# A change to a kernel

A Trainium2 kernel in raw Bass. Each change is traced through the code before it is run; then its result is given, and at the end why.

## The inputs

From the reference program:

~~~python
kernel_name = 'mk_conv_seq_d2_conv_nchw512_66f062'
~~~

The reference program's inputs, by name, type and shape:

~~~text
x: float32 [8, 512, 32, 32]
L0_conv_gn_w: float32 [512]
L0_conv_gn_b: float32 [512]
L0_conv_qkv_w: float32 [1536, 512]
L0_conv_qkv_b: float32 [1536]
L0_conv_proj_w: float32 [512, 512]
L0_conv_proj_b: float32 [512]
L1_conv_w_qkv: float32 [512, 1536]
L1_conv_b_qkv: float32 [1536]
L1_conv_w_proj: float32 [512, 512]
L1_conv_b_proj: float32 [512]
~~~

## The kernel

This version passes the check below. Parts that the changes do not touch are left out, as marked.

~~~python
from contextlib import ExitStack
import concourse.bass as bass
from concourse import mybir
F32 = mybir.dt.float32
F32R = mybir.dt.float32r
ALU = mybir.AluOpType
ACT = mybir.ActivationFunctionType
AX_X = mybir.AxisListType.X
P = 128
LAYERS = 2
HEADS = 8
BANK = 512
GROUPS = 32
# ... lines 14 to 20 stand in the diff
    between, after = [None] * SLOTS, [None] * SLOTS
    for u in range(SLOTS):
        if u % 4 == 3:
            between[u] = ("pv", 0, u // 4)
        if u % 4 == 0:
            between[u] = ("pv", 1, (u // 4 - 1) % 4)
    after[0], between[1] = ("vt", 0), ("vt", 1)
# ... lines 28 to 51 stand in the diff
    PAIRS = HEADS // 2
    D = C // HEADS
    SCALE = float(D) ** -0.5
    HALF = T // 2
    NC8 = T // P
    TURNS = LAYERS * IMAGES
    assert D == 64 and KC == 4 and PAIRS == 4 and HALF == BANK and NC8 * 2 == SLOTS
    with ExitStack() as ctx:
        def sb(name, shape, dt=F32):
# ... lines 61 to 72 stand in the diff
        klo = sb("k_lo", [P, 2, 2, T], F32R)
        vt = sb("v_channels", [P, T])
        vst = sb("v_pixels", [P, NC8, 4, D], F32R)
        probs = [sb(f"probs{i}", [P, T]) for i in range(4)]
        pt = [sb(f"probs_t{n}", [P, 2, NC8, 256], F32R) for n in ("hi", "lo")]
        o_half = sb("o_half", [P, 256])
        o_sum = sb("o_sum", [P, BANK])
        o_hi = sb("o_hi", [P, BANK], F32R)
# ... lines 81 to 83 left out
        bias = sb("bias", [P, LAYERS * PAIRS, 3])
        gnw = sb("gnw", [P, LAYERS, KC])
        gnb = sb("gnb", [P, LAYERS, KC])
# ... lines 87 to 93 stand in the diff
        cvar = sb("cvar", [P, KC])
        rstd = sb("rstd", [P, KC])
        power = sb("power", [P, KC])
        coef_a0 = sb("coef_a0", [P, KC])
        coef_a = sb("coef_a", [P, KC])
        coef_b = sb("coef_b", [P, KC])
# ... lines 100 to 102 left out
        ps_s = [ctx.enter_context(nc.psum_tensor(f"ps_scores{i}", [P, T], F32)) for i in range(2)]
        ps_t = ctx.enter_context(nc.psum_tensor("ps_transposed", [P, T], F32))
        ps_m = [ctx.enter_context(nc.psum_tensor(f"ps_small{i}", [P, BANK], F32)) for i in range(2)]
# ... lines 106 to 114 left out
        small_free = [sem(f"small_free{i}") for i in range(2)]
        to_act = sem("to_act")
        to_dve = sem("to_dve")
        hi_out = sem("hi_out")
        q_out = sem("q_out")
# ... lines 120 to 137 stand in the diff
        moments_ready = sem("moments_ready")
        var_ready = sem("var_ready")
        rstd_ready = sem("rstd_ready")
        coef_ready = sem("coef_ready")
        xn_ready = sem("xn_ready")
        x_hi = sem("x_hi")
        x_split = sem("x_split")
# ... lines 145 to 184 stand in the diff
                    for part in (HI, LO):
                        sp.dma_start(qst[part * D:part * D + D, par, h, :].bitcast(F32), nat[h * D:h * D + D, part, :].bitcast(F32)).then_inc(q_stacked, 16)
            def stack_k(par):
                sp.wait_ge(k_out, 1).then_inc(k_out, -1)
                for h in range(2):
# ... lines 190 to 244 stand in the diff
                h, qb = head_of(u), u // 2
                for half in range(2):
                    cols = slice(half * HALF, (half + 1) * HALF)
                    for n, k in enumerate((khi, klo)):
                        last = nc.tensor.matmul(ps_s[u % 2][:, cols], qst[:, par, h, qb * P:(qb + 1) * P], k[:, par, h, cols], start=n == 0, stop=n == 1)
                last.then_inc(scores_ready, 1)
            def transposes(u):
                pe.wait_ge(probs_ready, 1).then_inc(probs_ready, -1)
                for s in range(2):
                    pe.wait_ge(t_lo, 1).then_inc(t_lo, -1)
                    for c in range(4 * s, 4 * s + 4):
                        last = nc.tensor.transpose(ps_t[:, c * P:(c + 1) * P], probs[u % 4][:, c * P:(c + 1) * P], ident[:])
                    last.then_inc(t_ready, 1)
            def attend(key, h):
                out = start_small(key)
                for c in range(NC8):
                    for part in (HI, LO):
                        last = nc.tensor.matmul(out[:, 0:256], vst[:, c, 2 * h:2 * h + 2, :].rearrange("p a d -> p (a d)"), pt[part][:, h, c, :],
                                                start=c == 0 and part == HI, stop=c == NC8 - 1 and part == LO)
                last.then_inc(to_act, 1)
            def turn_v(key, half):
                out = start_small(key)
                for c in range(4):
                    last = nc.tensor.transpose(out[:, c * P:(c + 1) * P], vt[:, (4 * half + c) * P:(4 * half + c + 1) * P], ident[:])
                last.then_inc(to_act, 1)
# ... lines 270 to 276 stand in the diff
                out = start_small(key)
                nc.tensor.matmul(out[:, 0:2 * KC], averager[:], moments[:].rearrange("p c s -> p (c s)"), start=True, stop=True).then_inc(to_dve, 1)
            def group_var(key):
                pe.wait_ge(moments_ready, 1).then_inc(moments_ready, -1)
                out = start_small(key)
                nc.tensor.matmul(out[:, 0:KC], averager[:], cvar[:], start=True, stop=True).then_inc(to_dve, 1)
            def read_out(key):
                pe.wait_ge(small_free[bank[key]], 1)
            def run(key):
                kind = key[1]
                if kind == "pv":
                    attend(key, key[2])
                elif kind == "vt":
# ... lines 290 to 316 stand in the diff
            with pe.Fori(0, TURNS):
                for p in range(PAIRS):
# ... lines 319 to 325 stand in the diff
                            read_out((p, "k", 1))
                            pe.sem_inc(k_out, 1)
# ... lines 328 to 337 stand in the diff
                        if u + 3 == SLOTS:
                            pe.wait_ge(k_stacked, 128).then_inc(k_stacked, -128)
                        scores((u + 3) % SLOTS, par if u + 3 < SLOTS else 1 - par)
# ... lines 341 to 344 left out
            read_out((0, "pv", 1, 3))
            pe.sem_inc(o_out, 1)
            for c in range(KC):
# ... lines 348 to 354 stand in the diff
                act.wait_ge(max_ready, 1).then_inc(max_ready, -1)
                nc.scalar.activation(probs[u % 4][:], ps_s[u % 2][:], ACT.Exp, bias=neg_max[:, u % 2:u % 2 + 1],
                                     accum_out=row_sum[:, u % 2:u % 2 + 1]).then_inc(exp_done, 1)
# ... lines 358 to 369 stand in the diff
                h, q = head_of(u), u // 2 % 2 * P
                for s in range(2):
                    act.wait_ge(t_ready, 1).then_inc(t_ready, -1)
                    nc.scalar.activation(pt[HI][:, h, 4 * s:4 * s + 4, q:q + P], ps_t[:, s * BANK:(s + 1) * BANK].rearrange("p (c q) -> p c q", q=P), ACT.Copy).then_inc(t_hi, 1)
            def run(p, item, bias_of):
# ... lines 375 to 385 left out
                elif kind == "v":
                    add_bias_v(p, where[0], bias_of(2))
            def add_bias_v(p, half, bias_ap):
# ... lines 389 to 416 stand in the diff
                layer = i // IMAGES
                layer_next = (i + 1) // IMAGES % LAYERS
                layer_last = (i + TURNS - 1) // IMAGES % LAYERS
                for p in range(PAIRS):
                    pair = layer * PAIRS + p + 1 if p < 3 else layer_next * PAIRS
                    def bias_of(j):
                        return bias[:, bass.ds(pair, 1), j:j + 1].rearrange("p o j -> p (o j)")
                    after_last = None
                    for u, (between, after) in enumerate(zip(*schedule(p))):
# ... lines 426 to 443 stand in the diff
        def _(dve):
            def own(instruction):
                instruction.then_inc(dve_own, 1)
                dve.wait_ge(dve_own, 1).then_inc(dve_own, -1)
# ... lines 448 to 450 left out
            def inverse(u):
                dve.wait_ge(exp_done, 1).then_inc(exp_done, -1)
                dve.sem_inc(scores_free, 1)
                nc.vector.reciprocal(row_inv[:, u % 4:u % 4 + 1], row_sum[:, u % 2:u % 2 + 1]).then_inc(inv_ready, 1)
            def rest_qk(p, name, half, bias_ap):
# ... lines 456 to 458 left out
                nc.vector.scalar_tensor_tensor(out=nat[:, LO, cols], in0=ps_m[n][:], scalar=bias_ap, in1=nat[:, HI, cols].bitcast(F32),
                                               op0=ALU.add, op1=ALU.subtract).then_inc(small_free[n], 1)
            def sum_halves(p, h, qt):
# ... lines 462 to 464 left out
                nc.vector.tensor_tensor(o_sum[rows, (qt % 2) * 256:(qt % 2 + 1) * 256], ps_m[n][rows, 0:256], o_half[rows, :], ALU.add).then_inc(small_free[n], 1)
            def add_projection(p, half, c):
                dve.wait_ge(to_dve, 1).then_inc(to_dve, -1)
                n = bank[(p, "proj", half, c)]
                cols = slice(half * HALF, (half + 1) * HALF)
# ... lines 470 to 510 stand in the diff
                nc.vector.tensor_tensor(vst[:, 4 * half:4 * half + 4, 1:3, :], ps_m[n][:].rearrange("p (c h d) -> p c h d", c=4, h=2),
                                        vst[:, 4 * half:4 * half + 4, 0:4:3, :].bitcast(F32), ALU.subtract).then_inc(small_free[n], 1)
            def rest_t(u):
                h, q = head_of(u), u // 2 % 2 * P
                for s in range(2):
                    dve.wait_ge(t_hi, 1).then_inc(t_hi, -1)
                    nc.vector.tensor_tensor(pt[LO][:, h, 4 * s:4 * s + 4, q:q + P], ps_t[:, s * BANK:(s + 1) * BANK].rearrange("p (c q) -> p c q", q=P),
                                            pt[HI][:, h, 4 * s:4 * s + 4, q:q + P].bitcast(F32), ALU.subtract).then_inc(t_lo, 1)
            def run(p, item, bias_of):
# ... lines 520 to 524 left out
                elif kind == "vt":
                    rest_v(p, where[0])
# ... lines 527 to 543 stand in the diff
            nc.vector.memset(gate[:, 1, 0:1], 0.0)
            nc.vector.memset(gate[:, 1, 1:2], 1.0)
# ... lines 546 to 551 left out
            own(nc.vector.tensor_scalar(obias[:, 0, :], obias[:, 0, :], oscale[:, 0:1], None, ALU.mult))
            for n in range(2):
# ... lines 554 to 582 stand in the diff
                for p in range(PAIRS):
                    pair = layer * PAIRS + p + 1 if p < 3 else layer_next * PAIRS
                    def bias_of(j):
# ... lines 586 to 606 stand in the diff
        @block.gpsimd
        def _(pool):
            def own(instruction):
                instruction.then_inc(pool_own, 1)
                pool.wait_ge(pool_own, 1).then_inc(pool_own, -1)
# ... lines 612 to 626 stand in the diff
            own(nc.gpsimd.memset(ident[:], 0.0))
            nc.gpsimd.affine_select(out=ident[:], in_=ident[:], compare_op=ALU.not_equal, fill=1.0, base=0,
                                    pattern=[[-1, P]], channel_multiplier=1).then_inc(const_ready, 1)
            per_group = C // GROUPS
            own(nc.gpsimd.memset(averager[:], 1.0 / per_group))
            by_group = averager[:].rearrange("p (g m) -> p g m", m=per_group)
            own(nc.gpsimd.affine_select(out=by_group, in_=by_group, compare_op=ALU.is_ge, fill=0.0, base=0,
# ... lines 634 to 656 stand in the diff
    import concourse.bacc as bacc
    from concourse.bass_utils import run_bass_kernel_spmd
    B, C, H, W = x.shape
# ... lines 660 to 673 left out
        "pb": np.stack([lay_channels(L0_conv_proj_b), lay_channels(L1_conv_b_proj)]),
    }
# ... lines 676 to 682 stand in the diff
~~~

## The check

Each version is built for the chip and then run in the instruction-level simulator with its race detector on. The run must end, and the outputs must be finite and agree with the reference within bounds. A version can fail by a data race, a semaphore race, a deadlock, NaN or inf, wrong values, a read of memory that it has not written, or a refusal by the build. The simulator fills memory that was never written with NaN and refuses most reads of bytes that still belong to an earlier tile. The race detector takes semaphore waits and drains, with what follows from them, as order. Queue order serves between TensorE's matmuls and transposes, except in the row-tile case below; on another engine it does not order a compute instruction's write after an earlier compute instruction's read, whatever the distance. It also counts as data races, when nothing orders them, two engines on one PSUM bank and 32-partition quadrant, reads included; two matmuls from different row tiles of one tiling mode into one bank and quadrant; and two Pool instructions in which different Q7 cores both read or both write the same 16 partitions, the cores being counted from each operand's start partition. A wait on an engine's compute instruction covers its earlier compute instructions. Most reads of SBUF or PSUM bytes last written under another tensor's name are refused, padding included.

## Change 1, to the kernel above

~~~diff
--- before.py
+++ after.py
@@ -14,7 +14,16 @@
 EPS = 1e-6
 HI, LO = 0, 1
 SLOTS = 16
+STATS_PAIR = 1
+MEAN_SLOT, VAR_SLOT = 9, 15
 NORM_PAIR = 2
+NORM_SLOT = 6
+X_SLOTS = [(2, 10, 0, 0), (2, 11, 0, 1), (2, 12, 0, 2), (2, 14, 0, 3),
+           (2, 15, 1, 0), (3, 0, 1, 1), (3, 3, 1, 2), (3, 4, 1, 3)]
+K_OUT_SLOT = 11
+O_OUT_SLOTS = (1, 9)
+ACC_OUT_SLOT = 4
+SPLIT_W = {"v": (3, 4), "o": (6, 7), "q": (10, 11), "k": (14, 15)}
 def head_of(u):
     return u % 2
 def schedule(p):
@@ -28,24 +37,16 @@
     for c in range(4):
         after[2 + c] = ("proj", 1, c)
         after[11 + c] = ("proj", 0, c)
-    if p < 3:
-        places = {2: ("q", 0), 5: ("q", 1), 6: ("v", 0), 9: ("k", 0), 10: ("k", 1), 14: ("v", 1)}
-    else:
-        places = {5: ("q", 0), 6: ("q", 1), 9: ("k", 0), 10: ("k", 1), 13: ("v", 0), 14: ("v", 1)}
-    for u, item in places.items():
+    for u, item in {2: ("q", 0), 5: ("q", 1), 6: ("v", 0), 9: ("k", 0), 10: ("k", 1), 14: ("v", 1)}.items():
         between[u] = item
-    if p == NORM_PAIR:
-        after[9], after[10] = ("mean",), ("var",)
+    if p == STATS_PAIR:
+        after[MEAN_SLOT], after[VAR_SLOT] = ("mean",), ("var",)
     return between, after
 def group_banks():
     order = [(p, *item) for p in range(4) for pair in zip(*schedule(p)) for item in pair if item]
     assert len(order) % 2 == 0
     return {key: n % 2 for n, key in enumerate(order)}
-def q_out_slot(p):
-    return 1 + schedule(p)[0].index(("q", 1))
-K_OUT_SLOT = 11
-O_OUT_SLOTS = (1, 9)
-ACC_OUT_SLOT = 6
+Q_OUT_SLOT = 1 + schedule(0)[0].index(("q", 1))
 def build(nc, x, w, b, gn, pb, y):
     IMAGES, C, T = x.shape
     KC = C // P
@@ -61,12 +62,11 @@
             return ctx.enter_context(nc.sbuf_tensor(name, shape, dt))
         def sem(name):
             return ctx.enter_context(nc.semaphore(name))
-        split_w = nc.dram_tensor("split_w", (LAYERS * PAIRS, P, 4, 2, 512), F32, kind="Internal").ap()
         xs = sb("xs", [P, 2, KC, T], F32R)
         raw = sb("raw", [P, KC, T])
         acc = sb("acc", [P, KC, T])
-        wt = [sb(f"w_{n}", [P, 2, KC, P], F32R) for n in "qkv"]
-        wp = sb("w_proj", [P, 2, KC, P], F32R)
+        wt = {n: sb(f"w_{n}", [P, 2, KC, P], F32R) for n in "qkvo"}
+        stage = sb("w_stage", [P, KC, P])
         nat = sb("nat", [P, 2, T], F32R)
         qst = sb("q_stack", [P, 2, 2, T], F32R)
         khi = sb("k_hi", [P, 2, 2, T], F32R)
@@ -87,7 +87,6 @@
         gate = sb("gate", [P, LAYERS, 2])
         oscale = sb("oscale", [P, LAYERS])
         obias = sb("obias", [P, LAYERS, KC])
-        zero = sb("zero", [P, 1])
         stats = sb("stats", [P, KC, 2, 6])
         moments = sb("moments", [P, KC, 2])
         gmean = sb("gmean", [P, KC])
@@ -120,18 +119,21 @@
         k_out = sem("k_out")
         q_stacked = sem("q_stacked")
         k_stacked = sem("k_stacked")
-        w_used = sem("w_used")
-        w_ready = [sem(f"w_ready_{n}") for n in "qkv"]
-        wp_used = sem("wp_used")
-        wp_ready = sem("wp_ready")
+        w_first = [sem(f"w_first{i}") for i in range(3)]
+        stage_ready = sem("stage_ready")
+        stage_used = sem("stage_used")
+        wq_hi = sem("wq_hi")
+        wq_lo = sem("wq_lo")
+        w_hi = sem("w_hi")
+        w_ready = {n: sem(f"w_ready_{n}") for n in "qkvo"}
         o_out = sem("o_out")
+        o_hi_done = sem("o_hi_done")
         o_split = sem("o_split")
-        o_hi_done = sem("o_hi_done")
-        acc_ready = sem("acc_ready")
+        acc_ready = [sem(f"acc_ready{c}") for c in range(KC)]
         acc_done = sem("acc_done")
         out_ready = sem("out_ready")
-        stored = sem("stored")
-        copied = sem("copied")
+        stored = [sem(f"stored{c}") for c in range(KC)]
+        raw_first = [sem(f"raw_first{c}") for c in range(KC)]
         raw_ready = sem("raw_ready")
         raw_used = sem("raw_used")
         dve_own = sem("dve_own")
@@ -145,40 +147,24 @@
         params = sem("params")
         const_ready = sem("const_ready")
         pool_own = sem("pool_own")
-        w_raw = [sem(f"w_raw{i}") for i in range(2)]
-        w_hi = sem("w_hi")
-        w_lo = sem("w_lo")
-        w_stored = sem("w_stored")
         bank = group_banks()
-        w_slots = [probs[0], probs[1], probs[2], probs[3]]
-        LP = LAYERS * PAIRS
-        def pt_flat(part, s):
-            return pt[part][:, s].rearrange("p c q -> p (c q)")
+        KINDS = "qkvo"
+        def first_w(t, kind):
+            at = acc[:, 2, 0:BANK] if kind == "v" else acc[:, t, KINDS.index(kind) * BANK:(KINDS.index(kind) + 1) * BANK]
+            return at.rearrange("p (k m) -> p k m", k=KC)
         block = ctx.enter_context(nc.Block())
         @block.sync
         def _(sp):
+            for c in range(KC):
+                sp.dma_start(raw[:, c, :], x[0, c * P:(c + 1) * P, :]).then_inc(raw_first[c], 16)
+            sp.dma_start(acc[:, 0, :], w[0, :, 0:2, :].rearrange("p s n -> p (s n)")).then_inc(w_first[0], 16)
+            sp.dma_start(acc[:, 2, 0:BANK], w[0, :, 2, :]).then_inc(w_first[1], 16)
             sp.dma_start(bias[:], b.rearrange("t p j -> p t j")).then_inc(params, 16)
             sp.dma_start(gnw[:, 0, :], gn[0]).then_inc(params, 16)
             sp.dma_start(gnb[:, 0, :], gn[1]).then_inc(params, 16)
             sp.dma_start(obias[:], pb.rearrange("l p c -> p l c")).then_inc(params, 16)
-            for t in range(2):
-                for h in range(2):
-                    sp.dma_start(probs[2 * t + h][:], w[t, :, 2 * h:2 * h + 2, :].rearrange("p s n -> p (s n)")).then_inc(w_raw[t], 16)
-            sp.dma_start(raw[:], x[0].rearrange("(c p) t -> p c t", p=P)).then_inc(raw_ready, 16)
-            for t in range(LP):
-                s = t % 2
-                sp.wait_ge(w_lo, 1).then_inc(w_lo, -1)
-                for part in (HI, LO):
-                    sp.dma_start(split_w[t, :, :, part, :], pt_flat(part, s).bitcast(F32).rearrange("p (s n) -> p s n", s=4)).then_inc(w_stored, 16)
-                if t + 2 < LP:
-                    for h in range(2):
-                        sp.dma_start(probs[2 * s + h][:], w[t + 2, :, 2 * h:2 * h + 2, :].rearrange("p s n -> p (s n)")).then_inc(w_raw[s], 16)
-                sp.wait_ge(w_stored, 32 * (t + 1))
-                if t == 0:
-                    for j in range(3):
-                        sp.dma_start(wt[j][:].bitcast(F32), split_w[0, :, j].rearrange("p a (k m) -> p a k m", k=KC)).then_inc(w_ready[j], 16)
-                    sp.dma_start(wp[:].bitcast(F32), split_w[0, :, 3].rearrange("p a (k m) -> p a k m", k=KC)).then_inc(wp_ready, 16)
-            sp.dma_start(y[0:IMAGES].rearrange("i (a c) t -> (i a) (c t)", a=16), x.rearrange("i (a c) t -> (i a) (c t)", a=16)).then_inc(copied, 16)
+            sp.dma_start(acc[:, 1, :], w[1, :, 0:2, :].rearrange("p s n -> p (s n)")).then_inc(w_first[2], 16)
+            sp.dma_start(stage[:].rearrange("p k m -> p (k m)"), w[1, :, 2, :]).then_inc(stage_ready, 16)
             def stack_q(par):
                 sp.wait_ge(q_out, 1).then_inc(q_out, -1)
                 for h in range(2):
@@ -190,55 +176,65 @@
                     for dst, part in ((khi, HI), (klo, LO)):
                         for up in range(2):
                             sp.dma_start(dst[up * D:up * D + D, par, h, :].bitcast(F32), nat[h * D:h * D + D, part, :].bitcast(F32)).then_inc(k_stacked, 16)
-            def load_w(j, t):
-                sp.wait_ge(w_used, 1).then_inc(w_used, -1)
-                sp.dma_start(wt[j][:].bitcast(F32), split_w[bass.ds(t, 1), :, j].rearrange("o p a (k m) -> (o p) a k m", k=KC)).then_inc(w_ready[j], 16)
-            stack_q(0)
-            load_w(0, 1)
-            stack_k(0)
-            load_w(1, 1)
-            load_w(2, 1)
-            def store_image(at):
-                for c in range(KC):
-                    sp.wait_ge(out_ready, 1).then_inc(out_ready, -1)
-                    sp.dma_start(y[bass.ds(at, 1), c * P:(c + 1) * P, :].rearrange("o p t -> (o p) t"), acc[:, c, :]).then_inc(stored, 16)
-                sp.wait_ge(stored, KC * 16).then_inc(stored, -KC * 16)
-            with sp.Fori(0, TURNS) as i:
-                layer = i // IMAGES
+            def stage_w(kind, t):
+                sp.wait_ge(stage_used, 1).then_inc(stage_used, -1)
+                sp.dma_start(stage[:].rearrange("p k m -> p (k m)"),
+                             w[bass.ds(t, 1), :, KINDS.index(kind), :].rearrange("o p n -> (o p) n")).then_inc(stage_ready, 16)
+            def store(c, at):
+                sp.wait_ge(out_ready, 1).then_inc(out_ready, -1)
+                sp.dma_start(y[bass.ds(at, 1), c * P:(c + 1) * P, :].rearrange("o p t -> (o p) t"), acc[:, c, :]).then_inc(stored[c], 16)
+            def is_stored(c):
+                sp.wait_ge(stored[c], 16).then_inc(stored[c], -16)
+            def turn(i, layer, source, this, following, next_one):
                 layer_next = (i + 1) // IMAGES % LAYERS
                 for p in range(PAIRS):
-                    sp.wait_ge(wp_used, 1).then_inc(wp_used, -1)
-                    sp.dma_start(wp[:].bitcast(F32), split_w[bass.ds(layer * PAIRS + p, 1), :, 3].rearrange("o p a (k m) -> (o p) a k m", k=KC)).then_inc(wp_ready, 16)
-                    if p == 1:
-                        sp.wait_ge(raw_used, KC).then_inc(raw_used, -KC)
-                        sp.dma_start(raw[:], y[bass.ds(i + 1 + (i + 1) // IMAGES, 1)].rearrange("o (c p) t -> p (o c) t", p=P)).then_inc(raw_ready, 16)
-                    after = layer * PAIRS + p + 2 if p < 2 else layer_next * PAIRS + p - 2
+                    g2 = layer * PAIRS + p + 2 if p < 2 else layer_next * PAIRS + p - 2
+                    if p == 0:
+                        sp.wait_ge(raw_used, 2 * KC).then_inc(raw_used, -2 * KC)
+                        sp.dma_start(raw[:], following[bass.ds(next_one, 1)].rearrange("o (c p) t -> p (o c) t", p=P)).then_inc(raw_ready, 16)
+                    stage_w("o", layer * PAIRS + p)
+                    if p == 0:
+                        store(0, i)
                     stack_q((p + 1) % 2)
-                    load_w(0, after)
                     if p == 0:
-                        store_image(i + IMAGES)
-                        sp.wait_ge(copied, 16)
-                        sp.dma_start(acc[:], y[bass.ds(i + layer, 1)].rearrange("o (c p) t -> p (o c) t", p=P)).then_inc(acc_ready, 16)
+                        for c in range(1, KC):
+                            store(c, i)
+                            is_stored(c - 1)
+                            sp.dma_start(acc[:, c - 1, :], source[bass.ds(this, 1), (c - 1) * P:c * P, :].rearrange("o p t -> (o p) t")).then_inc(acc_ready[c - 1], 16)
+                    stage_w("q", g2)
+                    if p == 0:
+                        is_stored(KC - 1)
+                        sp.dma_start(acc[:, KC - 1, :], source[bass.ds(this, 1), (KC - 1) * P:C, :].rearrange("o p t -> (o p) t")).then_inc(acc_ready[KC - 1], 16)
                     stack_k((p + 1) % 2)
-                    load_w(1, after)
-                    load_w(2, after)
-            store_image(TURNS + IMAGES)
-            for j in range(3):
-                sp.wait_ge(w_ready[j], 16)
+                    stage_w("k", g2)
+                    stage_w("v", g2)
+            stack_q(0)
+            stack_k(0)
+            with sp.Fori(0, IMAGES - 1) as i:
+                turn(i, 0, x, i, x, i + 1)
+            with sp.Fori(IMAGES - 1, IMAGES) as i:
+                turn(i, 0, x, i, y, i - IMAGES + 2)
+            with sp.Fori(IMAGES, TURNS) as i:
+                turn(i, 1, y, i - IMAGES + 1, y, (i + 1) % IMAGES + 1)
+            for c in range(KC):
+                store(c, TURNS)
+            for c in range(KC):
+                is_stored(c)
+            sp.wait_ge(stage_ready, 16)
         @block.tensor
         def _(pe):
             def start_small(key):
                 n = bank[key]
                 pe.wait_ge(small_free[n], 1).then_inc(small_free[n], -1)
                 return ps_m[n]
-            def project_in(j, key, half):
+            def project_in(kind, key, half):
                 if half == 0:
-                    pe.wait_ge(w_ready[j], 16).then_inc(w_ready[j], -16)
+                    pe.wait_ge(w_ready[kind], 1).then_inc(w_ready[kind], -1)
                 out = start_small(key)
                 cols = slice(half * HALF, (half + 1) * HALF)
                 terms = [(wl, xl, k) for k in range(KC) for wl, xl in ((HI, HI), (HI, LO), (LO, HI))]
                 for n, (wl, xl, k) in enumerate(terms):
-                    last = nc.tensor.matmul(out[:], wt[j][:, wl, k, :], xs[:, xl, k, cols], start=n == 0, stop=n == len(terms) - 1)
+                    last = nc.tensor.matmul(out[:], wt[kind][:, wl, k, :], xs[:, xl, k, cols], start=n == 0, stop=n == len(terms) - 1)
                 last.then_inc(to_act, 1)
             def scores(u, par):
                 pe.wait_ge(scores_free, 1).then_inc(scores_free, -1)
@@ -270,7 +266,7 @@
             def project_out(key, c):
                 out = start_small(key)
                 for n, (wl, o) in enumerate(((HI, o_hi), (HI, o_lo), (LO, o_hi))):
-                    last = nc.tensor.matmul(out[:], wp[:, wl, c, :], o[:], start=n == 0, stop=n == 2)
+                    last = nc.tensor.matmul(out[:], wt["o"][:, wl, c, :], o[:], start=n == 0, stop=n == 2)
                 last.then_inc(to_dve, 1)
             def group_mean(key):
                 pe.wait_ge(moments_ready, 1).then_inc(moments_ready, -1)
@@ -290,27 +286,27 @@
                     turn_v(key, key[2])
                 elif kind == "proj":
                     if key[2:] == (0, 0):
-                        pe.wait_ge(wp_ready, 16).then_inc(wp_ready, -16)
+                        pe.wait_ge(w_ready["o"], 1).then_inc(w_ready["o"], -1)
                     if key[3] == 0:
                         pe.wait_ge(o_split, 1).then_inc(o_split, -1)
                     project_out(key, key[3])
                 elif kind in "qkv":
-                    project_in("qkv".index(kind), key, key[2])
+                    project_in(kind, key, key[2])
                 elif kind == "mean":
                     group_mean(key)
                 elif kind == "var":
                     group_var(key)
-            pe.wait_ge(const_ready, 2)
-            group_mean((NORM_PAIR, "mean"))
-            group_var((NORM_PAIR, "var"))
-            pe.wait_ge(x_split, KC).then_inc(x_split, -KC)
+            pe.wait_ge(const_ready, 3)
+            group_mean((STATS_PAIR, "mean"))
+            group_var((STATS_PAIR, "var"))
             for kind, out in (("q", q_out), ("k", k_out), ("v", None)):
                 for half in range(2):
+                    if kind == "q":
+                        pe.wait_ge(x_split, KC).then_inc(x_split, -KC)
                     run((3, kind, half))
                 if out is not None:
                     read_out((3, kind, 1))
                     pe.sem_inc(out, 1)
-            pe.wait_ge(wp_ready, 16).then_inc(wp_ready, -16)
             pe.wait_ge(k_stacked, 128).then_inc(k_stacked, -128)
             for u in range(3):
                 scores(u, 0)
@@ -319,7 +315,7 @@
                     par = p % 2
                     for u, (between, after) in enumerate(zip(*schedule(p))):
                         transposes(u)
-                        if u == q_out_slot(p):
+                        if u == Q_OUT_SLOT:
                             read_out((p, "q", 1))
                             pe.sem_inc(q_out, 1)
                         if u == K_OUT_SLOT:
@@ -328,10 +324,11 @@
                         if u in O_OUT_SLOTS:
                             read_out((p, "pv", 1, 3 if u == O_OUT_SLOTS[0] else 1))
                             pe.sem_inc(o_out, 1)
-                        if p == 0 and u == ACC_OUT_SLOT:
-                            read_out((p, "proj", 1, 3))
+                        if p == 0 and ACC_OUT_SLOT <= u < ACC_OUT_SLOT + KC:
+                            if u == ACC_OUT_SLOT + KC - 1:
+                                read_out((p, "proj", 1, KC - 1))
                             pe.sem_inc(acc_done, 1)
-                        if p == PAIRS - 1 and u == 5:
+                        if p == PAIRS - 1 and between in (("q", 0), ("q", 1)):
                             pe.wait_ge(x_split, KC).then_inc(x_split, -KC)
                         if between:
                             run((p, *between))
@@ -348,7 +345,7 @@
                 run((0, "proj", 1, c))
             read_out((0, "proj", 1, 2))
             read_out((0, "proj", 1, 3))
-            pe.sem_inc(acc_done, 1)
+            pe.sem_inc(acc_done, KC)
         @block.scalar
         def _(act):
             def exps(u):
@@ -358,12 +355,11 @@
             def round_qk(p, name, half, bias_ap):
                 act.wait_ge(to_act, 1).then_inc(to_act, -1)
                 nc.scalar.activation(nat[:, HI, half * HALF:(half + 1) * HALF], ps_m[bank[(p, name, half)]][:], ACT.Identity, bias=bias_ap).then_inc(hi_out, 1)
-                if half == 1:
-                    act.sem_inc(w_used, 1)
             def round_v(p, half):
                 act.wait_ge(to_act, 1).then_inc(to_act, -1)
                 nc.scalar.activation(vst[:, 4 * half:4 * half + 4, 0:4:3, :], ps_m[bank[(p, "vt", half)]][:].rearrange("p (c h d) -> p c h d", c=4, h=2), ACT.Copy).then_inc(hi_out, 1)
             def finish(c, at):
+                act.wait_ge(acc_done, 1).then_inc(acc_done, -1)
                 nc.scalar.activation(acc[:, c, :], acc[:, c, :], ACT.Identity, bias=obias[:, bass.ds(at, 1), c:c + 1].rearrange("p o c -> p (o c)"),
                                      scale=oscale[:, bass.ds(at, 1)]).then_inc(out_ready, 1)
             def round_t(u):
@@ -389,28 +385,34 @@
                 act.wait_ge(to_act, 1).then_inc(to_act, -1)
                 n = bank[(p, "v", half)]
                 nc.scalar.activation(vt[:, half * HALF:(half + 1) * HALF], ps_m[n][:], ACT.Identity, bias=bias_ap).then_inc(small_free[n], 1)
-                if half == 1:
-                    act.sem_inc(w_used, 1)
             def far_half(p, h, qt):
                 act.wait_ge(to_act, 1).then_inc(to_act, -1)
                 nc.scalar.activation(o_half[h * D:(h + 1) * D, :], ps_m[bank[(p, "pv", h, qt)]][(1 - h) * D:(2 - h) * D, 0:256], ACT.Copy).then_inc(hi_out, 1)
             def normalise(c):
                 nc.scalar.activation(raw[:, c, :], raw[:, c, :], ACT.Identity, bias=coef_b[:, c:c + 1], scale=coef_a[:, c:c + 1]).then_inc(xn_ready, 1)
-            for t in range(LP):
-                act.wait_ge(w_raw[t % 2], 32 * (t // 2 + 1))
-                if t >= 2:
-                    act.wait_ge(w_stored, 32 * (t - 1))
-                flat = pt_flat(HI, t % 2)
-                nc.scalar.activation(flat[:, 0:512], probs[2 * (t % 2)][:, 0:512], ACT.Copy, scale=SCALE)
-                nc.scalar.activation(flat[:, 512:1024], probs[2 * (t % 2)][:, 512:1024], ACT.Copy)
-                nc.scalar.activation(flat[:, 1024:2048], probs[2 * (t % 2) + 1][:], ACT.Copy).then_inc(w_hi, 1)
+            def round_w(kind, source):
+                nc.scalar.activation(wt[kind][:, HI], source, ACT.Copy, scale=SCALE if kind == "q" else 1.0).then_inc(wq_hi if kind == "q" else w_hi, 1)
+            def round_staged(kind):
+                act.wait_ge(stage_ready, 16).then_inc(stage_ready, -16)
+                round_w(kind, stage[:])
+            def round_o():
+                act.wait_ge(o_out, 1).then_inc(o_out, -1)
+                nc.scalar.activation(o_hi[:], o_sum[:], ACT.Copy).then_inc(o_hi_done, 1)
+            act.wait_ge(w_first[0], 16)
+            round_w("q", first_w(0, "q"))
+            round_w("k", first_w(0, "k"))
+            act.wait_ge(w_first[1], 16)
+            round_w("v", first_w(0, "v"))
             act.wait_ge(coef_ready, 1).then_inc(coef_ready, -1)
             for c in range(KC):
                 normalise(c)
             for kind in "qkv":
                 for half in range(2):
                     run(3, (kind, half), lambda j: bias[:, 0, j:j + 1])
-            act.wait_ge(w_stored, 32 * LP)
+                if kind == "q":
+                    act.wait_ge(w_first[2], 16)
+                if kind != "v":
+                    round_w(kind, first_w(1, kind))
             exps(0)
             exps(1)
             with act.Fori(0, TURNS) as i:
@@ -426,18 +428,21 @@
                         run(p, after_last, bias_of)
                         round_t(u)
                         exps((u + 2) % SLOTS)
+                        if u in O_OUT_SLOTS:
+                            round_o()
                         run(p, between, bias_of)
                         after_last = after
                         if p == 0 and ACC_OUT_SLOT <= u < ACC_OUT_SLOT + KC:
-                            if u == ACC_OUT_SLOT:
-                                act.wait_ge(acc_done, 1).then_inc(acc_done, -1)
                             finish(u - ACC_OUT_SLOT, layer_last)
-                        if p == NORM_PAIR and u >= 12:
-                            if u == 12:
+                        for kind, (hi_slot, _) in SPLIT_W.items():
+                            if u == hi_slot:
+                                round_staged(kind)
+                        if p == NORM_PAIR and NORM_SLOT <= u < NORM_SLOT + KC:
+                            if u == NORM_SLOT:
                                 act.wait_ge(coef_ready, 1).then_inc(coef_ready, -1)
-                            normalise(u - 12)
+                            normalise(u - NORM_SLOT)
             far_half(0, 1, 3)
-            act.wait_ge(acc_done, 1).then_inc(acc_done, -1)
+            round_o()
             for c in range(KC):
                 finish(c, LAYERS - 1)
         @block.vector
@@ -470,41 +475,58 @@
                 nc.vector.tensor_tensor(acc[:, c, cols], ps_m[n][:], acc[:, c, cols], ALU.add).then_inc(small_free[n], 1)
             def channel_stats(n):
                 c, half = n // 2, n % 2
-                if n == 0:
-                    dve.wait_ge(raw_ready, 16).then_inc(raw_ready, -16)
-                own(nc.vector.bn_stats(stats[:, c, half, :], raw[:, c, half * HALF:(half + 1) * HALF]))
+                nc.vector.bn_stats(stats[:, c, half, :], raw[:, c, half * HALF:(half + 1) * HALF]).then_inc(dve_own, 1)
             def channel_moments():
+                dve.wait_ge(dve_own, 2 * KC).then_inc(dve_own, -2 * KC)
                 for c in range(KC):
                     last = nc.vector.bn_aggr(moments[:, c, :], stats[:, c])
                 last.then_inc(moments_ready, 1)
-            def group_means():
+            def last_step():
+                dve.wait_ge(dve_own, 1).then_inc(dve_own, -1)
+            def group_mean():
                 dve.wait_ge(to_dve, 1).then_inc(to_dve, -1)
-                n = bank[(NORM_PAIR, "mean")]
-                own(nc.vector.tensor_copy(gmean[:], ps_m[n][:, 0:2 * KC].rearrange("p (c s) -> p c s", s=2)[:, :, 0]))
-                dve.sem_inc(small_free[n], 1)
-                own(nc.vector.tensor_tensor(cvar[:], moments[:, :, 0], gmean[:], ALU.subtract))
-                own(nc.vector.tensor_tensor(cvar[:], cvar[:], cvar[:], ALU.mult))
+                nc.vector.tensor_copy(gmean[:], ps_m[bank[(STATS_PAIR, "mean")]][:, 0:2 * KC].rearrange("p (c s) -> p c s", s=2)[:, :, 0]).then_inc(dve_own, 1)
+            def deviation():
+                last_step()
+                dve.sem_inc(small_free[bank[(STATS_PAIR, "mean")]], 1)
+                nc.vector.tensor_tensor(cvar[:], moments[:, :, 0], gmean[:], ALU.subtract).then_inc(dve_own, 1)
+            def deviation_squared():
+                last_step()
+                nc.vector.tensor_tensor(cvar[:], cvar[:], cvar[:], ALU.mult).then_inc(dve_own, 1)
+            def channel_variance():
+                last_step()
                 nc.vector.tensor_tensor(cvar[:], cvar[:], moments[:, :, 1], ALU.add).then_inc(moments_ready, 1)
-            def group_vars():
+            def group_variance():
                 dve.wait_ge(to_dve, 1).then_inc(to_dve, -1)
-                n = bank[(NORM_PAIR, "var")]
-                own(nc.vector.tensor_scalar(rstd[:], ps_m[n][:, 0:KC], EPS, None, ALU.add))
-                dve.sem_inc(small_free[n], 1)
-                dve.sem_inc(var_ready, 1)
-            def coefficients(at):
+                n = bank[(STATS_PAIR, "var")]
+                nc.vector.tensor_scalar(rstd[:], ps_m[n][:, 0:KC], EPS, None, ALU.add).then_inc(var_ready, 1)
+            def coef_1(at):
                 dve.wait_ge(rstd_ready, 1).then_inc(rstd_ready, -1)
-                w_ap = gnw[:, bass.ds(at, 1), :].rearrange("p o c -> p (o c)")
-                b_ap = gnb[:, bass.ds(at, 1), :].rearrange("p o c -> p (o c)")
-                on = gate[:, bass.ds(at, 1), 0:1].rearrange("p o c -> p (o c)")
-                off = gate[:, bass.ds(at, 1), 1:2].rearrange("p o c -> p (o c)")
-                own(nc.vector.tensor_tensor(coef_a0[:], rstd[:], w_ap, ALU.mult))
-                own(nc.vector.tensor_tensor(coef_b[:], gmean[:], coef_a0[:], ALU.mult))
-                own(nc.vector.tensor_tensor(coef_b[:], b_ap, coef_b[:], ALU.subtract))
-                own(nc.vector.tensor_scalar(coef_b[:], coef_b[:], on, None, ALU.mult))
-                nc.vector.tensor_scalar(coef_a[:], coef_a0[:], on, off, ALU.mult, ALU.add).then_inc(coef_ready, 1)
-            def round_x(c):
-                dve.wait_ge(xn_ready, 1).then_inc(xn_ready, -1)
-                nc.vector.tensor_copy(xs[:, HI, c, :], raw[:, c, :]).then_inc(x_hi, 1)
+                dve.sem_inc(small_free[bank[(STATS_PAIR, "var")]], 1)
+                nc.vector.tensor_tensor(coef_a0[:], rstd[:], gnw[:, bass.ds(at, 1), :].rearrange("p o c -> p (o c)"), ALU.mult).then_inc(dve_own, 1)
+            def coef_2(at):
+                last_step()
+                nc.vector.tensor_tensor(coef_b[:], gmean[:], coef_a0[:], ALU.mult).then_inc(dve_own, 1)
+            def coef_3(at):
+                last_step()
+                nc.vector.tensor_tensor(coef_b[:], gnb[:, bass.ds(at, 1), :].rearrange("p o c -> p (o c)"), coef_b[:], ALU.subtract).then_inc(dve_own, 1)
+            def coef_4(at):
+                last_step()
+                nc.vector.tensor_scalar(coef_b[:], coef_b[:], gate[:, bass.ds(at, 1), 0:1].rearrange("p o c -> p (o c)"), None, ALU.mult).then_inc(dve_own, 1)
+            def coef_5(at):
+                last_step()
+                nc.vector.tensor_scalar(coef_a[:], coef_a0[:], gate[:, bass.ds(at, 1), 0:1].rearrange("p o c -> p (o c)"),
+                                        gate[:, bass.ds(at, 1), 1:2].rearrange("p o c -> p (o c)"), ALU.mult, ALU.add).then_inc(coef_ready, 1)
+            def round_x(half, c):
+                cols = slice(half * HALF, (half + 1) * HALF)
+                nc.vector.tensor_copy(xs[:, HI, c, cols], raw[:, c, cols]).then_inc(x_hi, 1)
+            def rest_wq(source):
+                dve.wait_ge(wq_hi, 1).then_inc(wq_hi, -1)
+                nc.vector.scalar_tensor_tensor(out=wt["q"][:, LO], in0=source, scalar=SCALE, in1=wt["q"][:, HI].bitcast(F32),
+                                               op0=ALU.mult, op1=ALU.subtract).then_inc(wq_lo, 1)
+            def pass_wq():
+                dve.wait_ge(wq_lo, 1).then_inc(wq_lo, -1)
+                dve.sem_inc(w_ready["q"], 1)
             def rest_v(p, half):
                 dve.wait_ge(hi_out, 1).then_inc(hi_out, -1)
                 n = bank[(p, "vt", half)]
@@ -527,17 +549,13 @@
                 elif kind in ("q", "k"):
                     rest_qk(p, kind, where[0], bias_of("qk".index(kind)))
                 elif kind == "proj":
-                    if p == 0 and tuple(where) == (0, 0):
-                        dve.wait_ge(acc_ready, 16).then_inc(acc_ready, -16)
-                    add_projection(p, *where)
-                    if tuple(where) == (1, KC - 1):
-                        dve.sem_inc(wp_used, 1)
-                elif kind == "mean":
-                    group_means()
-                elif kind == "var":
-                    group_vars()
+                    half, c = where
+                    if p == 0 and half == 0:
+                        dve.wait_ge(acc_ready[c], 16).then_inc(acc_ready[c], -16)
+                    add_projection(p, half, c)
             nc.vector.memset(vst[:].rearrange("p c a d -> p (c a d)").bitcast(F32), 0.0)
-            nc.vector.memset(acc[:].rearrange("p c t -> p (c t)"), 0.0)
+            nc.vector.memset(acc[:, 2, BANK:], 0.0)
+            nc.vector.memset(acc[:, 3, :], 0.0)
             nc.vector.memset(o_sum[:], 0.0)
             nc.vector.memset(gate[:, 0, 0:1], 1.0)
             nc.vector.memset(gate[:, 0, 1:2], 0.0)
@@ -554,29 +572,34 @@
                 dve.sem_inc(small_free[n], 1)
             dve.sem_inc(scores_free, 2)
             dve.sem_inc(t_lo, 2)
-            for t in range(LP):
-                dve.wait_ge(w_hi, 1).then_inc(w_hi, -1)
-                hi, lo = pt_flat(HI, t % 2).bitcast(F32), pt_flat(LO, t % 2)
-                if t >= 2:
-                    dve.wait_ge(w_stored, 32 * (t - 1))
-                nc.vector.scalar_tensor_tensor(out=lo[:, 0:512], in0=probs[2 * (t % 2)][:, 0:512], scalar=SCALE, in1=hi[:, 0:512], op0=ALU.mult, op1=ALU.subtract)
-                nc.vector.tensor_tensor(lo[:, 512:1024], probs[2 * (t % 2)][:, 512:1024], hi[:, 512:1024], ALU.subtract)
-                nc.vector.tensor_tensor(lo[:, 1024:2048], probs[2 * (t % 2) + 1][:], hi[:, 1024:2048], ALU.subtract).then_inc(w_lo, 1)
-            for n in range(2 * KC):
-                channel_stats(n)
+            rest_wq(first_w(0, "q"))
+            pass_wq()
+            for c in range(KC):
+                dve.wait_ge(raw_first[c], 16)
+                channel_stats(2 * c)
+                channel_stats(2 * c + 1)
             channel_moments()
-            group_means()
-            group_vars()
-            coefficients(0)
-            for c in range(KC):
-                round_x(c)
+            group_mean()
+            deviation()
+            deviation_squared()
+            channel_variance()
+            group_variance()
+            for step in (coef_1, coef_2, coef_3, coef_4, coef_5):
+                step(0)
+            dve.wait_ge(xn_ready, KC).then_inc(xn_ready, -KC)
+            for half in range(2):
+                for c in range(KC):
+                    round_x(half, c)
             for kind in "qk":
                 for half in range(2):
                     run(3, (kind, half), lambda j: bias[:, 0, j:j + 1])
-            dve.wait_ge(w_stored, 32 * LP)
+                if kind == "q":
+                    rest_wq(first_w(1, "q"))
+                    pass_wq()
             maxima(0)
             maxima(1)
             inverse(0)
+            inverse(1)
             with dve.Fori(0, TURNS) as i:
                 layer = i // IMAGES
                 layer_next = (i + 1) // IMAGES % LAYERS
@@ -586,21 +609,34 @@
                         return bias[:, bass.ds(pair, 1), j:j + 1].rearrange("p o j -> p (o j)")
                     after_last = None
                     for u, (between, after) in enumerate(zip(*schedule(p))):
-                        inverse((u + 1) % SLOTS)
                         maxima((u + 2) % SLOTS)
                         run(p, after_last, bias_of)
                         rest_t(u)
+                        inverse((u + 2) % SLOTS)
                         run(p, between, bias_of)
                         after_last = after
-                        if p == NORM_PAIR:
-                            if u < 8:
-                                channel_stats(u)
-                            if u == 8:
-                                channel_moments()
-                            if u == 11:
-                                coefficients(layer_next)
-                        if p == PAIRS - 1 and u < KC:
-                            round_x(u)
+                        if u == SPLIT_W["q"][1]:
+                            rest_wq(stage[:])
+                        if u == SPLIT_W["q"][1] + 1:
+                            pass_wq()
+                            dve.sem_inc(stage_used, 1)
+                        if p == STATS_PAIR and u < 2 * KC:
+                            if u == 0:
+                                dve.wait_ge(raw_ready, 16).then_inc(raw_ready, -16)
+                            channel_stats(u)
+                        if p == STATS_PAIR and u == 2 * KC:
+                            channel_moments()
+                        if p == STATS_PAIR and MEAN_SLOT < u <= MEAN_SLOT + 4:
+                            (group_mean, deviation, deviation_squared, channel_variance)[u - MEAN_SLOT - 1]()
+                        if p == NORM_PAIR and u == 0:
+                            group_variance()
+                        if p == NORM_PAIR and 0 < u < NORM_SLOT:
+                            (coef_1, coef_2, coef_3, coef_4, coef_5)[u - 1](layer_next)
+                        for *at, half, c in X_SLOTS:
+                            if at == [p, u]:
+                                if half == 0:
+                                    dve.wait_ge(xn_ready, 1).then_inc(xn_ready, -1)
+                                round_x(half, c)
             sum_halves(0, 1, 3)
             for c in range(KC):
                 add_projection(0, 1, c)
@@ -612,15 +648,19 @@
             def scale_probs(u):
                 pool.wait_ge(inv_ready, 1).then_inc(inv_ready, -1)
                 nc.gpsimd.tensor_tensor(probs[u % 4][:], probs[u % 4][:], row_inv[:, u % 4:u % 4 + 1].to_broadcast([P, T]), ALU.mult).then_inc(probs_ready, 1)
-            def split_o():
-                pool.wait_ge(o_out, 1).then_inc(o_out, -1)
-                own(nc.gpsimd.tensor_tensor(o_hi[:], o_sum[:], zero[:, 0:1].to_broadcast([P, BANK]), ALU.add))
+            def rest_o():
+                pool.wait_ge(o_hi_done, 1).then_inc(o_hi_done, -1)
                 nc.gpsimd.tensor_tensor(o_lo[:], o_sum[:], o_hi[:].bitcast(F32), ALU.subtract).then_inc(o_split, 1)
-            def rest_x(c):
+            def rest_x(half, c):
                 pool.wait_ge(x_hi, 1).then_inc(x_hi, -1)
-                own(nc.gpsimd.tensor_tensor(xs[:, LO, c, :], raw[:, c, :], xs[:, HI, c, :].bitcast(F32), ALU.subtract))
+                cols = slice(half * HALF, (half + 1) * HALF)
+                own(nc.gpsimd.tensor_tensor(xs[:, LO, c, cols], raw[:, c, cols], xs[:, HI, c, cols].bitcast(F32), ALU.subtract))
                 pool.sem_inc(x_split, 1)
                 pool.sem_inc(raw_used, 1)
+            def rest_w(kind, source):
+                pool.wait_ge(w_hi, 1).then_inc(w_hi, -1)
+                own(nc.gpsimd.tensor_tensor(wt[kind][:, LO], source, wt[kind][:, HI].bitcast(F32), ALU.subtract))
+                pool.sem_inc(w_ready[kind], 1)
             def inverse_root():
                 pool.wait_ge(var_ready, 1).then_inc(var_ready, -1)
                 nc.gpsimd.tensor_tensor(rstd[:], rstd[:], power[:], ALU.pow).then_inc(rstd_ready, 1)
@@ -634,23 +674,36 @@
                                         pattern=[[-per_group, P // per_group], [0, per_group]], channel_multiplier=1))
             nc.gpsimd.affine_select(out=by_group, in_=by_group, compare_op=ALU.is_ge, fill=0.0, base=per_group - 1,
                                     pattern=[[per_group, P // per_group], [0, per_group]], channel_multiplier=-1).then_inc(const_ready, 1)
-            nc.gpsimd.memset(zero[:], 0.0)
-            own(nc.gpsimd.memset(power[:], -0.5))
+            nc.gpsimd.memset(power[:], -0.5)
+            nc.gpsimd.memset(wt["o"][:].rearrange("p a k m -> p (a k m)").bitcast(F32), 0.0)
+            nc.gpsimd.memset(pt[HI][:, 1].rearrange("p c q -> p (c q)").bitcast(F32), 0.0)
+            own(nc.gpsimd.memset(pt[LO][:, 1].rearrange("p c q -> p (c q)").bitcast(F32), 0.0))
+            pool.sem_inc(const_ready, 1)
+            for kind in "kv":
+                rest_w(kind, first_w(0, kind))
             inverse_root()
-            for c in range(KC):
-                rest_x(c)
+            for half in range(2):
+                for c in range(KC):
+                    rest_x(half, c)
+            rest_w("k", first_w(1, "k"))
             scale_probs(0)
+            scale_probs(1)
             with pool.Fori(0, TURNS):
                 for p in range(PAIRS):
                     for u in range(SLOTS):
-                        scale_probs((u + 1) % SLOTS)
+                        scale_probs((u + 2) % SLOTS)
                         if u in O_OUT_SLOTS:
-                            split_o()
-                        if p == NORM_PAIR and u == 11:
+                            rest_o()
+                        for kind in "kvo":
+                            if u == SPLIT_W[kind][1]:
+                                rest_w(kind, stage[:])
+                                pool.sem_inc(stage_used, 1)
+                        if p == NORM_PAIR and u == 0:
                             inverse_root()
-                        if p == PAIRS - 1 and u < KC:
-                            rest_x(u)
-            split_o()
+                        for *at, half, c in X_SLOTS:
+                            if at == [p, u]:
+                                rest_x(half, c)
+            rest_o()
 def kernel(x, L0_conv_gn_w, L0_conv_gn_b, L0_conv_qkv_w, L0_conv_qkv_b, L0_conv_proj_w, L0_conv_proj_b,
            L1_conv_w_qkv, L1_conv_b_qkv, L1_conv_w_proj, L1_conv_b_proj):
     import numpy as np
@@ -676,7 +729,7 @@
     arrays = {k: np.ascontiguousarray(a) for k, a in arrays.items()}
     nc = bacc.Bacc("TRN2", target_bir_lowering=False, num_devices=1)
     aps = [nc.dram_tensor(n, a.shape, mybir.dt.from_np(a.dtype), kind="ExternalInput").ap() for n, a in arrays.items()]
-    y = nc.dram_tensor("y", (3 * B + 1, C, H * W), F32, kind="ExternalOutput").ap()
+    y = nc.dram_tensor("y", (2 * B + 1, C, H * W), F32, kind="ExternalOutput").ap()
     build(nc, *aps, y)
     r = run_bass_kernel_spmd(nc, [arrays], core_ids=[0])
-    return r.results[0]["y"][2 * B + 1:].reshape(B, C, H, W)
+    return r.results[0]["y"][B + 1:].reshape(B, C, H, W)
~~~

### Trace

1. Hunk inventory, in diff order.
   - Constants: `STATS_PAIR = 1`, `MEAN_SLOT, VAR_SLOT = 9, 15`, `NORM_SLOT`, `X_SLOTS`, `ACC_OUT_SLOT = 4`, `SPLIT_W`.
   - `schedule`: one place table for all pairs. "mean" and "var" move to `after[9]` and `after[15]` of pair 1, so `group_banks` changes.
   - Buffers: `split_w` and `zero` go, `stage` and `wt["o"]` come.
   - Semaphores: `w_first`, `stage_ready`, `stage_used`, `wq_hi`, `wq_lo`, per-channel `acc_ready`, `stored` and `raw_first`.
   - SP: raw weights go into `acc` and `stage`, and three `Fori` loops call `turn`.
   - PE: `w_ready[kind]`, `const_ready` 3, `x_split` per half, `acc_done` per channel.
   - ACT: `round_w`, `round_staged`, `round_o`, `finish` with its own wait.
   - DVE: statistics are cut into steps `group_mean`, `deviation`, ..., `coef_5`, one per slot; `inverse` runs two ahead; `rest_wq`, `pass_wq`; `round_x` by halves.
   - Pool: `rest_w`, `rest_o`, new memsets, `rest_x` by halves.
   - Host: `y` has 2B+1 images.

2. Weights in the prologue. `acc[:, 0, :]` receives w[0] q and k, `acc[:, 2, 0:BANK]` v, `acc[:, 1, :]` w[1] q and k. ACT waits `w_first[0..2]` before each read. Pool follows by `w_hi`, DVE by `wq_hi`. The DVE memsets cover only `acc[:, 2, BANK:]` and `acc[:, 3, :]`, disjoint from the loads. The last read of `acc[:, 1]` by Pool sits in `own(...)` before `scale_probs(0)`, which gates PE and so the first `add_projection`. DVE's own read is closed by the `wq_lo` wait in `pass_wq`.

3. `stage` has one buffer. Consumption order per pair is v (3,4), o (6,7), q (10,11), k (14,15). SP loads v in the prologue, then o, q, k, v per pair. Can the DVE and Pool increments of `stage_used` mix? Each one follows a `stage_ready` that follows SP's previous `stage_used` wait, so only one is pending at a time. The w[1] v in `stage` meets slot 3 of pair 0, whose projections use pair 1: the index agrees.

4. Overwriting weights. `wt["o"]` HI is written at slot 6 after `round_t(6)`, whose `t_ready` comes from PE after `proj 1,3` of slot 5. q is used at 2 and 5 and written at 10, k used at 9 and 10 and written at 14, v used at 6 and 14 and written at 3 of the next pair. `round_t(u)` orders each the same way.

5. `xs` by halves. Half 0 is last read by k half 0 at slot 9 of pair 2. The first write is at slot 10, after DVE's k half 1 `run`, which depends on PE. Half 1 is last read by v half 1 at slot 14. DVE at slot 15 first runs `after[14]`, proj (0,3), which PE issues later than v. Ordered.

6. `acc_done` at u = 4..7. Items from slot 2: q0, proj(1,0), pv, proj(1,1), pv, proj(1,2), q1, proj(1,3). The projections share one bank, so `start_small` of each waits for the previous addition. Channel c is done by PE slot 4+c, and channel 3 has its `read_out`. Sound.

7. `dve_own`. Eight `channel_stats` increments at u = 0..7 meet `wait_ge(dve_own, 2 * KC)` at u = 8. No printed loop code between them uses `own`. Balanced.

8. Bank tokens around "mean" in pair 1. Each bank has one token: `for n in range(2):` ... `dve.sem_inc(small_free[n], 1)`. The order in `group_banks` is between, then after, slot by slot:
   - slot 9: k0 (m-1), mean (m)
   - slot 10: k1 (m+1); `after[10]` is now empty
   - slot 11: ("pv", 0, 2) (m+2), proj(0,0) (m+3)

   With banks as n % 2, pv(0,2) uses the same bank as mean.

9. Who returns mean's token? `run` no longer handles "mean". At u = 10 the DVE calls `group_mean`, which only increments `dve_own`. The token comes back in `deviation`: `dve.sem_inc(small_free[bank[(STATS_PAIR, "mean")]], 1)`, at u - MEAN_SLOT - 1 = 1, hence u = 11. In the loop body this call stands after `run(p, between, bias_of)` of the same slot.

10. Question: does DVE's `run` of slot 11 depend on that token? `between[11]` is ("pv", 0, 2). The dispatch and the head of `sum_halves` are in lines left out. The printed rest shows that `sum_halves` reads `ps_m[n]` and `o_half` and releases the bank, and ACT's `far_half` ends with `then_inc(hi_out, 1)`. The loop has no other call of `sum_halves`, so `run` must reach it, with a wait on ACT's result. `far_half` waits `to_act`, which `attend` raises only after `start_small(key)` has passed `pe.wait_ge(small_free[n], 1)`.

11. The cycle, in the first turn, pair 1, slot 11:
    - PE finishes `transposes(11)` and stops in `start_small` for pv(0,2), bank of mean at 0.
    - ACT does `round_t(11)` and `exps(13)`, then stops in `far_half` on `to_act`.
    - DVE passes `maxima(13)`, `rest_t(11)` and `inverse(13)`, then stops in `run(between)` on ACT.
    - `deviation`, the only increment that would free PE, stands behind that stop.

    Could a spare `hi_out` or token exist? The hi_out-raising activations (`round_qk`, `round_v`, `far_half`) match one DVE consumer each in the same order, and k1 goes to the other bank. No spare appears.

12. The same shape at "var", where every deciding line of the wait is printed. var is `after[15]` of pair 1 (index v), pair 2 slot 0 has pv(1,3) (v+1) and `after[0]` = ("vt", 0) (v+2), var's bank again. The token returns in `coef_1`, at pair 2, u = 1, after `run(p, after_last, bias_of)`. That call is `rest_v(p, 0)`, whose first line is `dve.wait_ge(hi_out, 1)`, fed by `round_v`, fed by `turn_v`, which waits for the token. A second closed cycle, reached even if the first were escaped.

13. Does the prologue avoid it? There `group_mean` through `coef_1` follow one another with no `run` between, so both tokens return and the loop is entered.

14. Remaining places, briefly. `const_ready` reaches 3, all from Pool. `raw_used` reaches 8 in the prologue and 8 per turn. The first turn's zero weights and zero `pt` are covered by Pool memsets before the third `const_ready`. No earlier race or refusal shows.

15. Weighing: the two token cycles are certain on every schedule, and the mean cycle comes first, in the first turn. Nothing found earlier fails. The forecast is that PE, ACT and DVE stop at pair 1, slot 11, and the run never ends.

Verdict before the run: it deadlocks (chance of passing: 5 in 100).

### Result

The version failed with a data race.

~~~text
RaceCondition: Single-core race (core 0)
WRITE(o_sum) without proper synchronization with prior op READ(o_sum) which is Pool instruction #42, but this WRITE is only synchronized with Pool instructions through #41.
Prior Instruction I-4695 :  PL TensorTensor out=[dt.float32r@o_lo_set:[[512, 128], [1, 512]]] in=[dt.float32@o_sum_set:[[512, 128], [1, 512]], dt.float32@o_hi_set:[[512, 128], [1, 512]]] op=AluOpType.subtract  update:S[o_split]++1
Current Instruction I-3818 : DVE TensorTensor out=[dt.float32@o_sum_set:[[512, 64], [1, 256]]] in=[dt.float32@ps_small0_set:[[512, 64], [1, 256]], dt.float32@o_half_set:[[256, 64], [1, 256]]] op=AluOpType.add  update:S[small_free0]++1
~~~

## Trying a fix

The Pool read #42 of `o_sum` is `rest_o`; the DVE write, covered only through #41, is `sum_halves` for ("pv", 0, 2): pair 0, slot 11, bank 0. PE issues that item before proj(0,0), where it waits on `o_split`, so only `transposes(11)` could carry order. Formerly `scale_probs(11)` followed `split_o`; with `scale_probs((u + 2) % SLOTS)` it precedes slot 9's `rest_o`. A repair must put Pool's read back before that `probs_ready`: `rest_o` goes first in its slot, keeping the two-ahead pipeline. The token cycles of steps 11 and 12 lie later and remain: `group_mean` and `group_variance` can return their own bank once their PSUM read has completed.

~~~diff
--- before.py
+++ after.py
@@ -486,8 +486,7 @@
             def group_mean():
                 dve.wait_ge(to_dve, 1).then_inc(to_dve, -1)
-                nc.vector.tensor_copy(gmean[:], ps_m[bank[(STATS_PAIR, "mean")]][:, 0:2 * KC].rearrange("p (c s) -> p c s", s=2)[:, :, 0]).then_inc(dve_own, 1)
+                own(nc.vector.tensor_copy(gmean[:], ps_m[bank[(STATS_PAIR, "mean")]][:, 0:2 * KC].rearrange("p (c s) -> p c s", s=2)[:, :, 0]))
+                dve.sem_inc(small_free[bank[(STATS_PAIR, "mean")]], 1)
             def deviation():
-                last_step()
-                dve.sem_inc(small_free[bank[(STATS_PAIR, "mean")]], 1)
                 nc.vector.tensor_tensor(cvar[:], moments[:, :, 0], gmean[:], ALU.subtract).then_inc(dve_own, 1)
             def deviation_squared():
@@ -500,8 +499,9 @@
                 dve.wait_ge(to_dve, 1).then_inc(to_dve, -1)
                 n = bank[(STATS_PAIR, "var")]
-                nc.vector.tensor_scalar(rstd[:], ps_m[n][:, 0:KC], EPS, None, ALU.add).then_inc(var_ready, 1)
+                own(nc.vector.tensor_scalar(rstd[:], ps_m[n][:, 0:KC], EPS, None, ALU.add))
+                dve.sem_inc(small_free[n], 1)
+                dve.sem_inc(var_ready, 1)
             def coef_1(at):
                 dve.wait_ge(rstd_ready, 1).then_inc(rstd_ready, -1)
-                dve.sem_inc(small_free[bank[(STATS_PAIR, "var")]], 1)
                 nc.vector.tensor_tensor(coef_a0[:], rstd[:], gnw[:, bass.ds(at, 1), :].rearrange("p o c -> p (o c)"), ALU.mult).then_inc(dve_own, 1)
             def coef_2(at):
@@ -692,7 +692,7 @@
                 for p in range(PAIRS):
                     for u in range(SLOTS):
-                        scale_probs((u + 2) % SLOTS)
                         if u in O_OUT_SLOTS:
                             rest_o()
+                        scale_probs((u + 2) % SLOTS)
                         for kind in "kvo":
                             if u == SPLIT_W[kind][1]:
~~~

Slot 9's `rest_o` now precedes `scale_probs(11)`, whose `probs_ready` PE takes before pv(0,2), so the DVE write follows Pool's read. `rest_o` needs only `o_out` of the same slot, which depends on no later probabilities, so no cycle arises. The mean and var tokens return before the slot that needs them, and `dve_own` stands at zero at both new `own` calls. The remaining risk is a fault past pair 0, slot 11, which the first run hid. Chance of passing: 77 in 100.

The patched version passed the check.

The run confirms all hunks together; it was not run on a chip, and neither token hunk was tested alone. The patch cures the race; at slots 1 and 9 `scale_probs` gives up its lead over `rest_o`. By the code, PE's `o_split` wait moved to before pv(0,2) would serve too, so "A repair must put Pool's read back" is too strict. "`rest_o` needs only `o_out`" is false: it waits `o_hi_done`, raised after `exps(u + 2)`. Var's token returns in slot 0, which needs it, not "before the slot".

## Why change 1 failed

By the check's rule, a wait on an engine's compute instruction covers its earlier compute instructions, not a later one in the same queue. Before the change Pool ran `scale_probs(10)`, `split_o`, then `scale_probs(11)`, so `transposes(11)` covered the read.

A chip is exposed too. The Trainium skill's overview says that engines run in parallel and that unsynchronised access to the same memory is a real hazard. Whether the timing would corrupt a value was not run.

The trace in hindsight. No step visited `o_sum`. Step 14 closed with "No earlier race or refusal shows", which is false, and step 15 relied on it, without following `rest_o` to the next `sum_halves`. Pool's new lead was not examined: step 1 lists only that `inverse` runs two ahead.

The cycles of steps 8 to 12 were not run: the race stopped the first run, and the patched version lacks both, because `group_mean` and `group_variance` return their bank tokens themselves. By the code they look real, though the mean cycle rests on the left-out head of `sum_halves`. Both also rest on the left-out dispatch in ACT's `run`, so step 12's "every deciding line of the wait is printed" claims too much. Step 15's "Nothing found earlier fails" held only for what had been looked at: pair 0 meets the race before pair 1 is reached.

To carry over. When a change makes one engine run a signalling instruction further ahead, list the reads and writes that used to precede that signal in its queue. For each, find the wait or drain that still orders the next conflicting access to the same bytes.
